# A change to a kernel

A Trainium2 kernel in raw Bass. Each change is traced through the code before it is run; then its result is given, and at the end why.

## The inputs

From the reference program:

~~~python
kernel_name = 'mk_adj_resnorm_d1_adj_128_269211'
_drawn_inputs = setup_inputs
def setup_inputs(seed: int = 0):
    np.random.seed(seed)
    _w = jnp.asarray
    def _rec_inputs():
        import jax
        import jax.numpy as jnp
        _gk = jax.random.key(seed)
        x = -9.806e-05 + 1 * jax.random.normal(jax.random.fold_in(_gk, 1), (8192, 128), jnp.float32)
        _a = jax.random.bernoulli(jax.random.fold_in(_gk, 2), 0.00390625, (8192, 8192))
        _a = jnp.logical_or(_a, jnp.eye(8192, dtype=bool))
        _af = _a.astype(jnp.float32)
        _af = _af * jax.random.uniform(jax.random.fold_in(_gk, 3), (8192, 8192), jnp.float32, 0.05, 1)
        adj = _af
        return x, adj
    x, adj = _rec_inputs()
    def _L0_gnn_setup():
        import jax, jax.numpy as jnp
        import numpy as np
        def _lap_mul(A, x):
            d = 1.0 / jnp.sqrt(jnp.sum(A, axis=-1))
            return d[:, None] * (A @ (d[:, None] * x))
        key = jax.random.key(seed)
        k1, k2, k3, k4, k5, k6 = jax.random.split(key, 6)
        N, D_IN, D_OUT = (4096, 128, 128)
        x = jax.random.normal(k1, (N, D_IN), dtype=jnp.float32)
        A = jax.random.uniform(k2, (N, N), dtype=jnp.float32)
        s1 = 1.0 / np.sqrt(D_IN)
        W1 = jax.random.uniform(k3, (D_IN, D_OUT), minval=-s1, maxval=s1, dtype=jnp.float32)
        b1 = jax.random.uniform(k4, (D_OUT,), minval=-s1, maxval=s1, dtype=jnp.float32)
        W2 = jax.random.uniform(k5, (D_IN, D_OUT), minval=-s1, maxval=s1, dtype=jnp.float32)
        b2 = jax.random.uniform(k6, (D_OUT,), minval=-s1, maxval=s1, dtype=jnp.float32)
        return {'x': x, 'A': A, 'W1': W1, 'b1': b1, 'W2': W2, 'b2': b2, 'sigma': 1, 'k': 4}
    _L0_gnn_all = _L0_gnn_setup()
    _L0_gnn_in = {k: v for k, v in _L0_gnn_all.items() if k in ('W1', 'b1', 'W2', 'b2', )}
    del _L0_gnn_all
    return {
        "x": x,
        "adj": adj,
        "L0_gnn_W1": _L0_gnn_in["W1"],
        "L0_gnn_b1": _L0_gnn_in["b1"],
        "L0_gnn_W2": _L0_gnn_in["W2"],
        "L0_gnn_b2": _L0_gnn_in["b2"],
    }
def setup_inputs(seed=0):
    import zlib
    import numpy as np
    out = dict(_drawn_inputs(seed))
    spreads = {}
    factors = {}
    for name, (base, spread) in spreads.items():
        noise = np.random.default_rng([zlib.crc32(name.encode()), seed]).standard_normal(out[name].shape)
        drawn = base * np.exp(spread * noise) if base else spread * noise
        out[name] = jnp.asarray(drawn.astype(out[name].dtype))
    for name, factor in factors.items():
        out[name] = (out[name] * factor).astype(out[name].dtype)
    return out
~~~

## The kernel

This version passes the check below. Parts that the changes do not touch are left out, as marked.

~~~python
import itertools
import numpy as np
import concourse.bass as bass
from concourse import mybir
from contextlib import ExitStack
F32 = mybir.dt.float32
F32R = mybir.dt.float32r
U32 = mybir.dt.uint32
ALU = mybir.AluOpType
ACT = mybir.ActivationFunctionType
AX = mybir.AxisListType.X
N, D, P = 8192, 128, 128
T = N // P
BC = 512
# ... lines 15 to 18 left out
G = T // GT
HB = 9
EC = 2 * BC
NE = N // EC
# ... lines 23 to 42 left out
FIN = (0, 1, 9, 2, 10, 3, 11, 4, 5, 12, 6, 7, 13, 8, 14, 15)
# ... lines 44 to 46 left out
PT = 2
PIECE = PT * BC
PIECES = GT // PT
RAW, SPLIT, BANKS = 4, 3, 2
# ... lines 51 to 53 left out
ON_POOL = tuple(k for k in range(HB * (GT // 2)) if k % 3 == 2 or 31 <= k)
# ... lines 55 to 103 left out
def build(nc, x, at, W1, b1, W2, b2, consts, out, xs_dram, xh_dram, xl_dram, acc_dram):
# ... lines 105 to 124 left out
            if n >= n_one and now[k] < n_one and k in X_FROM:
                return n_one + SLOTS_B + 1
            return left(now[k]) if now[k] < n_one else now[k] + 3
        return min((free_at(k), k) for k in may)[1]
    for n in range(n_one + len(two)):
        if n < n_one - STREAM_END:
            k = next_slot(n, [*range(SLOTS_A), *(k for k, b in SLOTS_Y.items() if left(n) <= B * (b + 1)),
                              *(k for k, b in X_FROM.items() if left(n) <= B * b)])
        elif n < n_one:
            k = next_slot(n, SLOTS_END)
        else:
            k = next_slot(n, [*range(SLOTS_B), *range(SLOTS_A, SLOTS_A + SLOTS_X)])
        slot_of.append(k)
        before_of.append(now[k])
        uses[k] += 1
        turn_of.append(16 * uses[k])
        now[k] = n
    last_in = {}
    for n in range(n_one):
        last_in[slot_of[n]] = n
    ctx = ExitStack()
    with ctx:
        top_of = {"next": -(-nc.sbuf_base // 64) * 64}
        def sb(name, shape, dt=F32, at=None):
            if at is None:
                at = top_of["next"]
                top_of["next"] += -(-int(np.prod(shape[1:])) * 4 // 64) * 64
            top_of[name] = at
            return nc.alloc_sbuf_tensor_at(name, shape, dt, offset=at)
        def sem(name):
            return ctx.enter_context(nc.semaphore(name))
        R1 = sb("R1", [P, 2 * N])
        R2 = sb("R2", [P, N])
        ring = sb("ring", [P, SLOTS_B, TB, BC])
        zh = sb("zh", [P, N], F32R)
        zl = sb("zl", [P, N], F32R)
        sqn = sb("sqn", [P, 2, BC], F32R)
        sel = sb("sel", [P, SQH, P], F32R)
# ... lines 163 to 170 stand in the diff
        rowsum = sb("rowsum", [P, T])
        dsc = sb("dsc", [P, T])
        sq = sb("sq", [P, T])
        d2s = sb("d2s", [P, T])
        sval_t = sb("sval_t", [P, T * KNN])
        tiny = sb("tiny", [P, 5, GT])
        xs = R1[:, 0:N].rearrange("p (t d) -> p t d", d=D)
        cache = sb("cache", [P, SLOTS_A - SLOTS_2, TB, BC], at=top_of["zh"])
        slots_a = [ring[:, k] for k in range(SLOTS_B)]
        slots_a += [R1[:, N + k * SLOT:N + (k + 1) * SLOT].rearrange("p (k c) -> p k c", c=BC) for k in range(2)]
        slots_a += [cache[:, k] for k in range(SLOTS_A - SLOTS_2)]
        slots_a += [R1[:, k * SLOT:(k + 1) * SLOT].rearrange("p (k c) -> p k c", c=BC) for k in (2, 3)]
        slots_a += [R2[:, b * BC:b * BC + SLOT].rearrange("p (k c) -> p k c", c=BC) for b in SLOTS_Y.values()]
        total = R1[:, N + 2 * SLOT:N + 3 * SLOT]
        tmp = R1[:, 2 * N - SLOT:2 * N]
        half = tmp[:, 0:2 * BC]
        part = tmp[:, 3 * BC:4 * BC]
        e_raw = tmp[:, 0:SQH * P]
        y = tmp[:, 0:BC]
        zn = tmp[:, BC:2 * BC].rearrange("p (j d) -> p j d", j=TB)
        window = tmp[:, 2 * BC:2 * BC + WIN]
        junk = tmp[:, 2 * BC + 256:2 * BC + 256 + P]
        z2 = tmp[:, 3 * BC:4 * BC]
        score = [R1[:, 0:N], R1[:, N:2 * N]]
        raw = [ring[:, :].rearrange("p s k c -> p (s k c)")[:, i * PIECE:(i + 1) * PIECE]
               .rearrange("p (k c) -> p k c", k=PT) for i in range(RAW)]
# ... lines 197 to 202 stand in the diff
        sq_row = {c: R2[:, i * EC:(i + 1) * EC].rearrange("p (b c) -> p b c", b=2) for i, c in enumerate(SEEDED[:-1])}
        over_sq = sb("over_sq", [P, 2, 2, BC], at=top_of["sqn"])
        sq_row[SEEDED[-1]] = over_sq[:, :, 1]
        at_ = [max(HB * BC, (len(SEEDED) - 1) * EC)]
        def cut(n):
            at_[0] += n
            return R2[:, at_[0] - n:at_[0]]
        xg = cut(GT * D).rearrange("p (j d) -> p j d", j=GT)
        flush = cut(BC)
        top = cut(GT * TOP).rearrange("p (j m) -> p j m", j=GT)
        place = cut(GT * TOP).bitcast(U32).rearrange("p (j m) -> p j m", j=GT)
        pairs = cut(GT * 2).rearrange("p (j m) -> p j m", j=GT)
        dist = cut(GT * KNN).rearrange("p (j m) -> p j m", j=GT)
        near = cut(GT * KNN).rearrange("p (j m) -> p j m", j=GT)
        sval = sval_t[:, :].rearrange("p (t m) -> p t m", t=T)
        sidx = cut(T * KNN).bitcast(U32).rearrange("p (t m) -> p t m", t=T)
        assert at_[0] + GT * D <= N
        xgl = sb("xgl", [P, GT, D], F32R, at=top_of["R2"] + 4 * at_[0])
        xsh = sb("xsh", [P, T, D], F32R, at=top_of["zh"])
        xsl = sb("xsl", [P, T, D], F32R, at=top_of["zl"])
        over1 = top_of["R1"] + 4 * N
        ah_2 = [sb(f"ah_2{k}", [P, TB, BC], F32R, at=over1 + k * SLOT * 4) for k in range(2)]
        al_2 = [sb(f"al_2{k}", [P, TB, BC], F32R, at=top_of["R1"] + k * SLOT * 4) for k in range(2)]
        x_last = sb("x_last", [P, 2, 2, TB, D], F32R, at=over1 + 2 * SLOT * 4)
        def half_of_xs(part, q):
            if q >= B - 2:
                return x_last[:, q - (B - 2), part]
            return (xsh, xsl)[part][:, q * TB:(q + 1) * TB]
        spare = R2[:, (B - 1) * BC:B * BC]
        raw_t = [R1[:, k * SLOT:(k + 1) * SLOT].rearrange("p (k c) -> p k c", c=BC) for k in range(3)]
        for name, where in (("raw_sq", top_of["sqn"]), ("raw_z", top_of["zl"] + 3 * SLOT * 4),
                            ("raw_ring", top_of["ring"] + 3 * SLOT * 4)):
            raw_t.append(sb(name, [P, TB, BC], at=where)[:, :, :])
        def low_tile(t):
            return xsl[:, t] if t < (G - 2) * GT else xsh[:, t + GT]
        ah_t = [sb(f"ah_t{k}", [P, TB, BC], F32R, at=top_of["ring"] + k * SLOT * 4) for k in range(2)]
        al_t = [sb("al_t0", [P, TB, BC], F32R, at=top_of["ring"] + 2 * SLOT * 4),
                sb("al_t1", [P, TB, BC], F32R, at=top_of["R1"] + 3 * SLOT * 4)]
# ... lines 241 to 244 left out
        gx = [cut1(TB * KNN * D).rearrange("p (j m d) -> p j m d", j=TB, m=KNN) for _ in range(2)]
# ... lines 246 to 249 left out
        small = sb("small", [P, 2 * TB * (6 + 2 + 1 + 1)])
# ... lines 251 to 258 left out
        PS = ctx.enter_context(nc.psum_tensor("PS", [P, 8, BC], F32))
# ... lines 260 to 281 left out
        zt = sem("zt")
        z2_ok = sem("z2_ok")
        zl_ok = sem("zl_ok")
        sqs = sem("sqs")
        sqn_ok = sem("sqn_ok")
        dve = sem("dve")
        dve3 = sem("dve3")
        dve4 = sem("dve4")
        act1 = sem("act1")
        st_ok = sem("st_ok")
        gram = sem("gram")
        copied = sem("copied")
        placed = sem("placed")
        dist_ok = sem("dist_ok")
        near_ok = sem("near_ok")
        act3 = sem("act3")
        r2_ok = sem("r2_ok")
        root2_ok = sem("root2_ok")
        s_xn = sem("s_xn")
        xg_ok = sem("xg_ok")
        s_xg = sem("s_xg")
        s_xg_last = sem("s_xg_last")
        sq_rows = sem("sq_rows")
        sq_row_ok = sem("sq_row_ok")
        seeded = sem("seeded")
        ah_read = sem("ah_read")
        rounded_pool = sem("rounded_pool")
        s_acc = sem("s_acc")
        s_acc_in = [sem(f"s_acc_in{k}") for k in range(len(ACC_AT))]
        ld_b = [sem(f"ld_b{s}") for s in range(RAW)]
        prodb = sem("prodb")
        flushed = sem("flushed")
        s_split = sem("s_split")
        s_xs = [sem(f"s_xs{k}") for k in range(G - 1)]
        ld_t = [sem(f"ld_t{k}") for k in range(RAW_T)]
        rounded = sem("rounded")
        rest = sem("rest")
# ... lines 319 to 324 stand in the diff
        recip_ok = sem("recip_ok")
        xg_scaled = sem("xg_scaled")
        rnd_t = sem("rnd_t")
        al_pool = sem("al_pool")
        al_dve = sem("al_dve")
        prod_t = sem("prod_t")
        light_ok = sem("light_ok")
        s_gx = [[sem(f"s_gx{k}_{j}") for j in range(TB)] for k in range(2)]
        wt_ok = sem("wt_ok")
        gs_ok = sem("gs_ok")
        u_ok = sem("u_ok")
        yf_light = sem("yf_light")
        yf_heavy = sem("yf_heavy")
        v_ok = sem("v_ok")
        s_xb = [sem(f"s_xb{k}") for k in range(2)]
        var_ok = sem("var_ok")
        std_ok = sem("std_ok")
        shift_ok = sem("shift_ok")
        out_ok = sem("out_ok")
        s_out = [sem(f"s_out{k}") for k in range(2)]
        block = ctx.enter_context(nc.Block())
        class Link:
            def __init__(self, eng, own, base):
                self.eng, self.own, self.base, self.n = eng, own, base, 0
            def __call__(self, ins):
                self.n += 1
                ins.then_inc(self.own, 1)
                self.eng.wait_ge(self.own, self.base + self.n)
        def hold(eng):
            eng.sem_inc(gate, 1)
        def bcast(ap, n):
            return ap.unsqueeze(len(ap.shape)).to_broadcast(list(ap.shape) + [n])
        def refine(link, eng, r, y0, a, y1):
            link(eng.tensor_tensor(a, y0, y0, ALU.mult))
            link(eng.tensor_tensor(a, a, r, ALU.mult))
            hold(eng)
            link(eng.tensor_scalar(a, a, -0.5, 1.5, ALU.mult, ALU.add))
# ... lines 362 to 375 left out
        assert max(prod_at[r, q] for r, q in flat if q < 2 * TB) <= prod_at[B - 1, 2 * TB - 1]
# ... lines 377 to 389 left out
        def rounds(k):
            return sum(i in ON_POOL for i in range(k))
        def wait_rounded(eng, g, k):
            if k in ON_POOL:
                eng.wait_ge(rounded_pool, rounds(NP) * g + rounds(k) + 1)
            else:
                eng.wait_ge(rounded, (NP - rounds(NP)) * g + k - rounds(k) + 1)
        def is_first(n):
            return isinstance(n, int) and n == 0
        n_light = [sum(b in LIGHTS for b in FIN[:f + 1]) for f in range(B)]
        n_heavy = [f + 1 - n_light[f] for f in range(B)]
        plain = [h >= LAST for b, h in tail]
        halved = [u for u in range(len(tail)) if not plain[u]]
        place_of = {u: n for n, u in enumerate(halved)}
        def wait_rest(eng, u, part_=RESTS - 1):
            if place_of[u] < BY_POOL:
                eng.wait_ge(al_pool, place_of[u] + 1)
            else:
                eng.wait_ge(al_dve, RESTS * (place_of[u] - BY_POOL) + part_ + 1)
        def wait_halves_free(eng, u):
            if place_of[u] >= 2:
                eng.wait_ge(prod_t, halved[place_of[u] - 2] + 1)
        def wait_yf(eng, f):
            if FIN[f] in LIGHTS:
                eng.wait_ge(yf_light, n_light[f])
            else:
                eng.wait_ge(yf_heavy, n_heavy[f])
        NP, LATE, LATE_IN, GAP = HB * PIECES, 10, 18, 5
        early, late = NP - LATE, LATE
        turn = [[[] for _ in range(NE)] for _ in range(GT)]
        for k in range(late):
            at_k = (2 * k + 1) * LATE_IN // (2 * late)
            turn[at_k // NE][at_k % NE].append((2, early + k))
        for k in range(early):
            at_k = 2 * NE + GAP + ((k + 1) * ((GT - 2) * NE - GAP) - 1) // early
            turn[at_k // NE][at_k % NE].append((1, k))
        turn_last = [[[bk for bk in cell if bk[0] == 2] for cell in row] for row in turn]
        for k in range(NP):
            at_k = 2 * NE + GAP + ((k + 1) * ((GT - 2) * NE - GAP) - 1) // NP
            turn_last[at_k // NE][at_k % NE].append((1, k))
        def is_last(g):
            return isinstance(g, int) and g == G - 1
# ... lines 432 to 437 stand in the diff
                u = at[k - PREP_BACK] + PREP_ON if k >= PREP_BACK else at[NP + k - PREP_BACK] + PREP_ON - GT * NE
                back = 1 + u // (GT * NE)
                cells[u // NE % GT][u % NE].append((back, k))
            return cells
        at_late = {early + k: GT * NE + (2 * k + 1) * LATE_IN // (2 * late) for k in range(late)}
        at_of = {**{k: 2 * NE + GAP + ((k + 1) * ((GT - 2) * NE - GAP) - 1) // early for k in range(early)}, **at_late}
        at_last = {k: 2 * NE + GAP + ((k + 1) * ((GT - 2) * NE - GAP) - 1) // NP for k in range(NP)}
        prep = prepared(at_of)
        prep_last = [[[bk for bk in cell if bk[0] == 2] for cell in row] for row in prep]
        for k in range(NP):
            u = at_last[k - PREP_BACK] + PREP_ON if k >= PREP_BACK else at_late[NP + k - PREP_BACK] + PREP_ON - GT * NE
            u = min(u, GT * NE - 1)
            prep_last[u // NE][u % NE].append((1, k))
        def prepared_at(g, j, c):
            table = prep_last if isinstance(g, int) and g == G - 1 else prep
            return [(back, k) for back, k in table[j][c] if not isinstance(g, int) or g >= back]
        @block.sync
        def _(sp):
            sp.dma_start(ident[:, :], consts[:, C_ID:C_ID + P]).then_inc(s_const, 16)
            sp.dma_start(e_raw, consts[:, C_E:C_E + SQH * P]).then_inc(s_const, 16)
            sp.dma_start(window, consts[:, C_WIN:C_WIN + WIN]).then_inc(s_const, 16)
            sp.dma_start(masks[:, :], consts[:, C_MASK:C_MASK + 2]).then_inc(s_const, 16)
            sp.dma_start(w1[:, :], W1).then_inc(s_const, 16)
            sp.dma_start(w2[:, :], W2).then_inc(s_const, 16)
            sp.dma_start(b1r[:, :], b1.partition_broadcast(P)).then_inc(s_const, 16)
            sp.dma_start(b2r[:, :], b2.partition_broadcast(P)).then_inc(s_const, 16)
            for n, (b, q) in enumerate(one + two):
                m = before_of[n]
                if m is not None and m >= n_one:
                    sp.wait_ge(al_ok, m - n_one + 1)
                elif n >= n_one and slot_of[n] in X_FROM:
                    sp.wait_ge(prod1, len(flat))
                    sp.wait_ge(xl_ok, len(halves))
                elif m is not None:
                    sp.wait_ge(rows_added, (B - 1) * (m // B) + max(m % B, 1))
                    if one[m] in prod_at:
                        sp.wait_ge(prod1, prod_at[one[m]])
                sp.dma_start(slots_a[slot_of[n]], at[b, q]).then_inc(ld_a[slot_of[n]], 16)
# ... lines 476 to 483 left out
            sp.dma_start(xg, x[:, 0:GT]).then_inc(s_xn, 16)
            def group_loads(g, first):
                for k in range(NP):
                    ib, p = k // PIECES, k % PIECES
                    if not first or k >= RAW:
                        sp.wait_ge(prodb, g * NP + (k - RAW + 1))
                    half = p % (TB // PT) * PT
                    src = at[ib, bass.ds(g * (GT // TB) + p // (TB // PT), 1), :, half:half + PT, :]
                    sp.dma_start(raw[k % RAW], src.rearrange("o p k c -> p (o k) c")).then_inc(ld_b[k % RAW], 16)
                    if k == FIRST_LOADS - 1:
                        sp.wait_ge(xg_ok, g + 1)
                        dst = xs_dram[bass.ds(g * GT * P, GT * P)]
                        sp.dma_start(dst.rearrange("(t p) d -> p t d", p=P), xg).then_inc(s_xg, 16)
# ... lines 497 to 501 left out
                        sp.dma_start(xg, x[:, bass.ds((g + 1) * GT, GT)]).then_inc(s_xn, 16)
# ... lines 503 to 505 left out
            def load_t(u):
# ... lines 507 to 509 left out
                elif u >= RAW_T:
                    wait_rest(sp, u - RAW_T)
                sp.dma_start(raw_t[u % RAW_T], at[b, h]).then_inc(ld_t[u % RAW_T], 16)
# ... lines 513 to 528 left out
            sp.wait_ge(prodb, NP * (G - 1))
# ... lines 530 to 543 left out
        def _(pe):
# ... lines 545 to 558 left out
            def row_sums(b):
# ... lines 560 to 562 left out
                for j in range(TB):
                    i = pe.matmul(PS[:, YB, j:j + 1], part[:, j * P:(j + 1) * P], ones[:, :], start=True, stop=True)
# ... lines 565 to 574 left out
            def z_raw(pi):
# ... lines 576 to 579 left out
                for j in range(TB):
                    i = pe.matmul(PS[:, 4, j * P:(j + 1) * P], y[:, j * P:(j + 1) * P], w1[:, :],
# ... lines 582 to 600 left out
            assert made[B - 2] == len(two) - 1
            for n, (b, q) in enumerate(two):
                first, last = n == last_quad[b] - ends_of[b], n == last_quad[b] - 1
                bank = PS[:, bank_2[b]]
# ... lines 605 to 610 left out
                for k in range(TB):
                    pe.matmul(bank, half_of_xs(0, q)[:, k], ah_2[n % 2][:, k], start=first and k == 0, stop=False)
                    pe.matmul(bank, half_of_xs(1, q)[:, k], ah_2[n % 2][:, k], start=False, stop=False)
                pe.wait_ge(al_ok, n + 1)
                for k in range(TB):
                    i = pe.matmul(bank, half_of_xs(0, q)[:, k], al_2[n % 2][:, k],
# ... lines 617 to 625 left out
            def scores(g, j, c, first):
                par = j % 2
                if c == 0:
                    pe.wait_ge(st_ok, 2 * (GT * g + j) + 2)
                if first and j == 0:
                    pe.wait_ge(z2_ok, min(B, 2 * c + 4))
                    pe.wait_ge(zl_ok, min(B, 2 * c + 4))
                on_seed = is_seeded(first, j, c)
                if first and j == PLAIN_TILES and c == 0:
                    pe.wait_ge(sq_row_ok, len(SEEDED))
                if on_seed:
                    pe.wait_ge(seeded, len(SEEDED) * (GT * g + j - PLAIN_TILES) + c - SEEDED[-1] + 1)
                elif not (first and j == 0):
                    pe.wait_ge(copied, NE * (GT * g + j) + (c - 2 if c >= 3 else (-1, 0, -2)[c]))
                elif c >= 2:
                    pe.wait_ge(copied, c - 1)
                for h in range(2):
                    cc = 2 * c + h
                    bank = pair(first, j, c)[:, h]
                    cols = slice(cc * BC, (cc + 1) * BC)
                    pe.matmul(bank, zst[:, par, 0], zh[:, cols], start=not on_seed, stop=False, skip_group_check=True)
                    pe.matmul(bank, zst[:, par, 0], zl[:, cols], start=False, stop=False, skip_group_check=True)
                    i = pe.matmul(bank, zst[:, par, 1], zh[:, cols], start=False, stop=on_seed, skip_group_check=True)
                if not on_seed:
                    if first and j == 0 and c % (NE // 2) == 0:
                        pe.wait_ge(sqn_ok, 1 + c // (NE // 2))
                    for h in range(2):
                        cc = 2 * c + h
                        i = pe.matmul(pair(first, j, c)[:, h], sel[:, cc % SQH], sqn[:, cc // SQH], start=False,
                                      stop=True, skip_group_check=True)
                i.then_inc(gram, 1)
            def squares_row(i):
                c = SEEDED[i]
                before = [k for k in range(i) if SEEDED[k] % 3 == c % 3]
                if before:
                    pe.wait_ge(sq_row_ok, before[-1] + 1)
                else:
                    pe.wait_ge(copied, PLAIN_TILES * NE)
                for h in range(2):
                    cc = 2 * c + h
# ... lines 666 to 678 stand in the diff
                for kk in range(PT):
                    t = p * PT + kk
                    pe.matmul(bank, xgh[:, t], ah[:, s, kk], start=p == 0 and kk == 0, stop=False)
                    i = pe.matmul(bank, xgl[:, t], ah[:, s, kk], start=False, stop=False)
                i.then_inc(ah_read, 1)
                if k == NP - 1:
                    second_half(g, k)
            def second_half(g, k):
                ib, p = k // PIECES, k % PIECES
                pe.wait_ge(rest, NP * g + k + 1)
                for kk in range(PT):
                    i = pe.matmul(PS[:, 4 + ib % BANKS], xgh[:, p * PT + kk], al[:, k % RAW, kk], start=False,
                                  stop=p == PIECES - 1 and kk == PT - 1)
                i.then_inc(prodb, 1)
            def group_pe(g):
                for j in range(GT):
                    for c in range(NE):
                        scores(g, j, c, is_first(g))
                        if is_first(g) and (j, c) == (0, 0):
                            z_raw(B - 1)
                            z_transposed(B - 2)
                            squares(B - 3)
                        if is_first(g) and (j, c) == (0, 1):
                            z_transposed(B - 1)
                            squares(B - 2)
                        if is_first(g) and (j, c) == (0, 2):
                            squares(B - 1)
                        if is_first(g) and (j, c) == (PLAIN_TILES - 1, NE - 1):
                            for i in range(len(SEEDED)):
                                squares_row(i)
                        for back, k in pieces_at(g, j, c):
                            piece(g - back, k)
            pe.wait_ge(y_saved, B)
            for g in (0, 1, 2):
                group_pe(g)
            with pe.Fori(3, G - 1) as g:
                group_pe(g)
            group_pe(G - 1)
            pe.wait_ge(copied, NE * T)
            pe.wait_ge(flushed, HB * (G - 1))
            def quad(u):
                b, h = tail[u]
                light = b in LIGHTS
                bank = PS[:, 2 + b % 2] if light else PS[:, (b - HB) % 2]
# ... lines 723 to 727 left out
                if plain[u]:
                    pe.wait_ge(xg_ok, G)
                    pe.wait_ge(ld_t[u % RAW_T], 16 * (u // RAW_T + 1))
                    for k in range(TB):
                        i = pe.matmul(bank, xg[:, (h * TB + k) % GT], raw_t[u % RAW_T][:, k],
# ... lines 733 to 738 left out
                for k in range(TB):
                    t = h * TB + k
                    pe.matmul(bank, xsh[:, t], ah_t[n % 2][:, k], start=first and k == 0, stop=False)
                    pe.matmul(bank, low_tile(t), ah_t[n % 2][:, k], start=False, stop=False)
                for k in range(TB):
                    if k % (TB // RESTS) == 0:
                        wait_rest(pe, u, k * RESTS // TB)
                    i = pe.matmul(bank, xsh[:, h * TB + k], al_t[n % 2][:, k], start=False, stop=False)
                i.then_inc(prod_t, 1)
            def gathered(f):
                light = FIN[f] in LIGHTS
                bank = PS[:, 4 + f % 2] if light else PS[:, (FIN[f] - HB) % 2]
# ... lines 751 to 753 left out
                for j in range(TB):
                    i = pe.matmul(bank[:, j * P:(j + 1) * P], gs[f % 2][:, j], ident[:, :],
# ... lines 756 to 774 left out
        def _(act):
            saved = 0
            def high_half(q):
# ... lines 778 to 782 left out
                act.activation(half_of_xs(0, q), xs[:, q * TB:(q + 1) * TB], ACT.Copy).then_inc(xh_ok, 1)
            def round_2(n):
# ... lines 785 to 789 left out
                act.activation(ah_2[n % 2][:, :, :], slots_a[slot_of[n_one + n]], ACT.Copy).then_inc(rnd_2, 1)
            for b in range(B):
# ... lines 792 to 801 left out
                while saved < B and all(q <= b for r, q in flat if r == saved):
# ... lines 803 to 806 left out
                    act.activation(R2[:, saved * BC:(saved + 1) * BC], PS[:, saved % YB], ACT.Copy)\
# ... lines 808 to 819 left out
            def z_split(pi):
                b = blocks2[pi]
                act.wait_ge(zt, pi + 1)
                act.activation(zh[:, b * BC:(b + 1) * BC], PS[:, 5], ACT.Copy)
# ... lines 824 to 844 left out
            def round_piece(g, k):
                turns = (NP // RAW) * g + k // RAW + 1
                n = NP * g + k
                act.wait_ge(ld_b[k % RAW], 16 * turns)
                if not (isinstance(g, int) and n < SPLIT):
                    act.wait_ge(ah_read, n - SPLIT + 1)
                    act.wait_ge(rest, n - SPLIT + 1)
                act.activation(ah[:, k % SPLIT], raw[k % RAW], ACT.Copy).then_inc(rounded, 1)
            def flush_unit(g, ib):
                act.wait_ge(prodb, PIECES * (HB * g + ib + 1))
                if not (isinstance(g, int) and g == 0 and ib == 0):
                    act.wait_ge(s_acc, 16 * (HB * g + ib))
                act.activation(flush, PS[:, 4 + ib % BANKS], ACT.Copy).then_inc(flushed, 1)
            def copy_squares(i):
                act.wait_ge(y_ok, B)
                act.wait_ge(sq_rows, i + 1)
                act.activation(sq_row[SEEDED[i]], pair(False, 0, SEEDED[i]), ACT.Copy).then_inc(sq_row_ok, 1)
            def seed(c):
                act.activation(pair(False, 0, c), sq_row[c], ACT.Copy).then_inc(seeded, 1)
            def group_act(g):
                first = isinstance(g, int) and g == 0
                for j in range(GT):
                    for c in range(NE):
                        if c == 0 and not (first and j < 2):
                            act.wait_ge(placed, GT * g + j - 1)
                        if c == 0 and first and j == 0:
                            act.wait_ge(prod2, len(two))
                            act.wait_ge(xl_ok, len(halves))
                        if c == 0 and first and j == 1:
                            act.wait_ge(sqs, B)
                        act.wait_ge(gram, NE * (GT * g + j) + c + 1)
                        act.activation(score[j % 2][:, c * EC:(c + 1) * EC].rearrange("p (b c) -> p b c", b=2),
                                       pair(first, j, c), ACT.Copy).then_inc(copied, 1)
                        if first and (j, c) == (PLAIN_TILES - 1, NE - 1):
                            for i in range(len(SEEDED)):
                                copy_squares(i)
                            act.wait_ge(sq_row_ok, len(SEEDED))
                            seed(SEEDED[-1])
                        if first and (j, c) == (0, 0):
                            z_split(B - 2)
                            z_squares(B - 1)
                        if first and (j, c) == (0, 1):
                            z_split(B - 1)
                        if not first and (j, c) == (1, 3):
                            s_of_distances(g - 1)
                        if not first and (j, c) == (1, 6):
                            root_of_sums(g - 1)
                        if c + 3 in SEEDED and not (first and j < PLAIN_TILES):
                            act.wait_ge(copied, NE * (GT * g + j) + c + 1)
                            seed(c + 3)
                        last = is_last(g) and j == GT - 1
                        if c == SEEDED[-1] + 3 and not (first and j < PLAIN_TILES) and not last:
# ... lines 897 to 903 stand in the diff
                        for back, k in pieces_at(g, j, c):
                            if k and k % PIECES == 0:
                                flush_unit(g - back, k // PIECES - 1)
            group_act(0)
            for g in (1, 2):
                group_act(g)
            with act.Fori(3, G - 1) as g:
                group_act(g)
            group_act(G - 1)
            flush_unit(G - 2, HB - 1)
            act.wait_ge(prodb, NP * (G - 1))
            def round_t(u):
                act.wait_ge(ld_t[u % RAW_T], 16 * (u // RAW_T + 1))
                wait_halves_free(act, u)
                act.activation(ah_t[place_of[u] % 2][:, :, :], raw_t[u % RAW_T], ACT.Copy).then_inc(rnd_t, 1)
            def load_xb(f):
                if f >= 2:
                    act.wait_ge(out_ok, f - 1)
                act.dma_start(xb[f % 2], x[:, FIN[f] * TB:(FIN[f] + 1) * TB]).then_inc(s_xb[f % 2], 16)
            def weigh(f, j):
                act.wait_ge(s_gx[f % 2][j], 16 * KNN * (f // 2 + 1))
                t = FIN[f] * TB + j
                for m in range(KNN):
                    i = act.activation(gx[f % 2][:, j, m], gx[f % 2][:, j, m], ACT.Copy, scale=sval[:, t, m:m + 1])
                i.then_inc(wt_ok, 1)
            def heavy_y(f):
                act.wait_ge(u_ok, f + 1)
                if f >= 2:
                    act.wait_ge(v_ok, f - 1)
                act.activation(yf[f % 2], PS[:, (FIN[f] - HB) % 2], ACT.Copy).then_inc(yf_heavy, 1)
            def root_var(f):
                act.wait_ge(var_ok, f + 1)
                act.activation(rstd[f % 2], mv[f % 2][:, :, 1], ACT.Sqrt).then_inc(std_ok, 1)
            def normalize(f):
                act.wait_ge(shift_ok, f + 1)
                if f >= 2:
                    act.wait_ge(s_out[f % 2], 16 * (f // 2))
                for j in range(TB):
# ... lines 942 to 974 left out
        def _(pool):
            def stationary(g, j, first):
                if not (first and j < 2):
                    pool.wait_ge(gram, NE * (GT * g + j - 1))
                    hold(pool)
# ... lines 980 to 982 left out
            def add_unit(g, ib):
                pool.wait_ge(flushed, HB * g + ib + 1)
                hold(pool)
# ... lines 986 to 989 left out
            def rest_of_piece(g, k):
                n = NP * g + k
                if k in ON_POOL:
                    pool.wait_ge(ld_b[k % RAW], 16 * ((NP // RAW) * g + k // RAW + 1))
                    hold(pool)
                    if not (isinstance(g, int) and n < SPLIT):
                        pool.wait_ge(ah_read, n - SPLIT + 1)
                        hold(pool)
                        pool.wait_ge(rest, n - SPLIT + 1)
                        hold(pool)
                    pool.tensor_copy(ah[:, k % SPLIT], raw[k % RAW]).then_inc(rounded_pool, 1)
                wait_rounded(pool, g, k)
                pool.tensor_tensor(al[:, k % RAW], raw[k % RAW], ah[:, k % SPLIT].bitcast(F32), ALU.subtract)\
                    .then_inc(rest, 1)
            def take_first(g):
                if not is_first(g):
                    pool.wait_ge(near_ok, g)
                    hold(pool)
                pool.wait_ge(placed, GT * g + 1)
                hold(pool)
                pool.tensor_scalar(dist[:, 0:1], top[:, 0:1, 0:KNN], -2.0, None, ALU.mult)
                pool.tensor_copy(sidx[:, bass.ds(g * GT, 1)], place[:, 0:1, 0:KNN]).then_inc(taken, 1)
            def take_others(g):
                lk = Link(pool, pool3, CHAIN * g)
                pool.wait_ge(taken, g + 1)
                hold(pool)
                pool.wait_ge(placed, GT * (g + 1))
                hold(pool)
                lk(pool.tensor_scalar(dist[:, 1:GT], top[:, 1:GT, 0:KNN], -2.0, None, ALU.mult))
                hold(pool)
                lk(pool.tensor_tensor(dist, dist, bcast(sq[:, bass.ds(g * GT, GT)], KNN), ALU.add))
                hold(pool)
                pool.tensor_scalar(dist, dist, 0.0, D2_EPS, ALU.max, ALU.add).then_inc(dist_ok, 1)
                pool.tensor_copy(sidx[:, bass.ds(g * GT + 1, GT - 1)], place[:, 1:GT, 0:KNN]).then_inc(idx_ok, 1)
            def near_sums(g):
# ... lines 1025 to 1027 left out
                hold(pool)
                lk(pool.tensor_tensor(pairs, near[:, :, 0:2], near[:, :, 2:4], ALU.add))
                hold(pool)
                lk(pool.tensor_tensor(tiny[:, 2], pairs[:, :, 0], pairs[:, :, 1], ALU.add))
                hold(pool)
# ... lines 1033 to 1035 left out
                hold(pool)
            def scale_of_rows(g):
                lk = Link(pool, pool3, CHAIN * g + 4)
                pool.wait_ge(recip_ok, g + 1)
                hold(pool)
                refine(lk, pool, tiny[:, 0], tiny[:, 3], tiny[:, 2], tiny[:, 4])
                hold(pool)
                lk(pool.tensor_copy(d2s[:, bass.ds(g * GT, GT)], tiny[:, 4]))
                assert 4 + lk.n == CHAIN
                pool.sem_inc(d2_ok, 1)
            def scale_xg(g):
                pool.wait_ge(s_xn, 16 * (g + 1))
                hold(pool)
                pool.wait_ge(d2_ok, g + 1)
                hold(pool)
                pool.tensor_tensor(xg, xg, bcast(tiny[:, 4], D), ALU.mult).then_inc(xg_scaled, 1)
            def high_of_xg(g):
                if not is_first(g):
                    pool.wait_ge(prodb, NP * g)
                    hold(pool)
                    pool.wait_ge(s_split, 32 * g)
                    hold(pool)
                pool.wait_ge(xg_scaled, g + 1)
                hold(pool)
                pool.tensor_copy(xgh[:, 0:PT], xg[:, 0:PT]).then_inc(xgh_ok, 1)
                pool.wait_ge(xgh_ok, 2 * g + 1)
                hold(pool)
                pool.tensor_tensor(xgl[:, 0:PT], xg[:, 0:PT], xgh[:, 0:PT].bitcast(F32), ALU.subtract)\
                    .then_inc(xg_first, 1)
                pool.tensor_copy(xgh[:, PT:GT], xg[:, PT:GT]).then_inc(xgh_ok, 1)
            def low_of_xg(g):
                pool.wait_ge(xgh_ok, 2 * g + 2)
                hold(pool)
                pool.tensor_tensor(xgl[:, PT:GT], xg[:, PT:GT], xgh[:, PT:GT].bitcast(F32), ALU.subtract)\
                    .then_inc(xg_ok, 1)
            def group_pool(g):
                first = isinstance(g, int) and g == 0
                for j in range(GT):
                    if j < GT - 1:
                        stationary(g, j + 1, first)
                    elif not (isinstance(g, int) and g == G - 1):
                        stationary(g + 1, 0, False)
                    for c in range(NE):
                        if not first and (j, c) == (1, 1):
                            take_others(g - 1)
                        if not first and (j, c) == (1, 4):
                            near_sums(g - 1)
                        if not first and (j, c) == (2, 0):
                            scale_of_rows(g - 1)
                        if (j, c) == (3, 0) and not is_last(g):
                            take_first(g)
                        if not first and (j, c) == (2, 0):
# ... lines 1088 to 1099 stand in the diff
            pool.wait_ge(z2_ok, 2 + GT // TB)
            pool.wait_ge(zl_ok, 2 + GT // TB)
            stationary(0, 0, True)
            group_pool(0)
            for g in (1, 2):
                group_pool(g)
            with pool.Fori(3, G - 1) as g:
                group_pool(g)
            group_pool(G - 1)
            add_unit(G - 2, HB - 1)
            for u in range(BY_POOL):
                pool.wait_ge(rnd_t, u + 1)
                pool.tensor_tensor(al_t[u % 2][:, :, :], raw_t[u % RAW_T], ah_t[u % 2][:, :, :].bitcast(F32),
                                   ALU.subtract).then_inc(al_pool, 1)
            pool.wait_ge(xg_ok, G)
            dst = xs_dram[(G - 1) * GT * P:G * GT * P]
            pool.dma_start(dst.rearrange("(t p) d -> p t d", p=P), xg).then_inc(s_xg_last, 16)
            pool.wait_ge(idx_ok, G)
            pool.wait_ge(s_xg, 16 * (G - 1))
            pool.wait_ge(s_xg_last, 16)
            for f in range(B):
                for j in range(TB):
                    if f >= 2:
                        pool.wait_ge(gs_ok, TB * (f - 2) + j + 1)
                    for m in range(KNN):
                        pool.indirect_dma_start(
                            gx[f % 2][:, j, m], None, xs_dram,
                            bass.IndirectOffsetOnAxis(ap=sidx[:, FIN[f] * TB + j, m:m + 1], axis=0))\
                            .then_inc(s_gx[f % 2][j], 16)
        @block.vector
        def _(v):
            link = Link(v, dve, 0)
            v.memset(ones[:, :], 1.0).then_inc(dve, 1)
            link.n += 1
            v.wait_ge(s_const, 16 * 8)
            link(v.tensor_copy(sel[:, :, :].rearrange("p k m -> p (k m)"), e_raw))
            v.sem_inc(const_ok, 1)
# ... lines 1137 to 1153 left out
            def scale_xs(b):
# ... lines 1155 to 1159 left out
                v.tensor_tensor(xs[:, cols], xs[:, cols], bcast(dsc[:, cols], D), ALU.mult).then_inc(xs_ok, 1)
# ... lines 1161 to 1193 left out
            def make_z(pi):
# ... lines 1195 to 1199 left out
                for j in range(TB):
                    t = b * TB + j
                    i = v.scalar_tensor_tensor(zn[:, j], PS[:, 4, j * P:(j + 1) * P], dsc[:, t:t + 1], b1r[:, :],
# ... lines 1203 to 1218 left out
            def squares_split(h, step):
# ... lines 1220 to 1226 left out
                if step == 3:
                    link(v.scalar_tensor_tensor(sqn[:, h], sqn[:, h].bitcast(F32), masks[:, 0:1], spare,
                                                ALU.mult, ALU.add))
                    v.sem_inc(sqn_ok, 1)
            squares_at = made[blocks2.index(SQH - 1)] + 8
            assert squares_at + 3 < len(two)
# ... lines 1233 to 1251 left out
            def find(g, j):
                v.wait_ge(copied, NE * (GT * g + j + 1))
                hold(v)
                if not is_first(g) and j < 2:
                    v.wait_ge((taken, idx_ok)[j], g)
                    hold(v)
                if not is_first(g) and j == 1:
                    v.wait_ge(root2_ok, g)
                    hold(v)
# ... lines 1261 to 1263 left out
                hold(v)
# ... lines 1265 to 1284 left out
            def scale_last_xg(g):
                v.wait_ge(s_xn, 16 * (g + 1))
                v.tensor_tensor(xg, xg, bcast(tiny[:, 4], D), ALU.mult).then_inc(xg_ok, 1)
# ... lines 1288 to 1320 left out
            def add_bias(f):
                v.wait_ge(s_xb[f % 2], 16 * (f // 2 + 1))
                lt(v.tensor_tensor(xb[f % 2], xb[f % 2], b2r[:, :].unsqueeze(1).to_broadcast([P, TB, D]), ALU.add))
# ... lines 1324 to 1373 left out
def kernel(x, adj, L0_gnn_W1, L0_gnn_b1, L0_gnn_W2, L0_gnn_b2):
# ... lines 1375 to 1377 left out
    at = np.ascontiguousarray(adj.reshape(B, BC, T // TB, TB, P).transpose(0, 2, 4, 3, 1))
    arrays = {
        "x": np.ascontiguousarray(np.asarray(x).reshape(T, P, D).transpose(1, 0, 2)), "at": at,
# ... lines 1381 to 1386 left out
    out = nc.dram_tensor("out", (P, T, D), F32, kind="ExternalOutput").ap()
    xs_dram = nc.dram_tensor("xs_dram", (N, D), F32, kind="Internal").ap()
    xh_dram, xl_dram = (nc.dram_tensor(n, (G, P, GT, D), F32, kind="Internal").ap() for n in ("xh_dram", "xl_dram"))
# ... lines 1390 to 1392 left out
    return np.ascontiguousarray(r.results[0]["out"].reshape(P, T, D).transpose(1, 0, 2)).reshape(N, D)
~~~

## The check

Each version is built for the chip and then run in the instruction-level simulator with its race detector on. The run must end, and the outputs must be finite and agree with the reference within bounds. A version can fail by a data race, a semaphore race, a deadlock, NaN or inf, wrong values, a read of memory that it has not written, or a refusal by the build. The simulator fills memory that was never written with NaN and refuses most reads of bytes that still belong to an earlier tile.

## Change 1, to the kernel above

~~~diff
--- before.py
+++ after.py
@@ -163,8 +163,8 @@
         zst = sb("zst", [P, 2, 2, P], F32R)
         ident = sb("ident", [P, P])
         w1 = sb("w1", [P, D])
+        b1r = sb("b1r", [P, D])
         w2 = sb("w2", [P, D])
-        b1r = sb("b1r", [P, D])
         b2r = sb("b2r", [P, D])
         masks = sb("masks", [P, 2])
         ones = sb("ones", [P, 1])
@@ -197,6 +197,9 @@
         over = top_of["ring"] + RAW * PIECE * 4
         ah = sb("ah", [P, SPLIT, PT, BC], F32R, at=over)
         al = sb("al", [P, RAW, PT, BC], F32R, at=top_of["ring"])
+        passed = sb("passed", [P, 4])
+        x_plain = sb("x_plain", [P, PT, D], at=top_of["w1"])
+        assert top_of["b1r"] == top_of["w1"] + D * 4
         xgh = sb("xgh", [P, GT, D], F32R, at=over + SPLIT * PIECE * 4)
         assert over + SPLIT * PIECE * 4 + GT * D * 4 <= top_of["ring"] + SLOTS_B * SLOT * 4
         acc = R2[:, 0:HB * BC]
@@ -319,6 +322,7 @@
         idx_ok = sem("idx_ok")
         xgh_ok = sem("xgh_ok")
         xg_first = sem("xg_first")
+        x_plain_ok = sem("x_plain_ok")
         d2_ok = sem("d2_ok")
         pool3 = sem("pool3")
         taken = sem("taken")
@@ -432,6 +436,8 @@
         def pieces_at(g, j, c):
             table = turn_last if isinstance(g, int) and g == G - 1 else turn
             return [(back, k) for back, k in table[j][c] if not isinstance(g, int) or g >= back]
+        def is_plain(g, k):
+            return isinstance(g, int) and g == G - 2 and k % PIECES == 0
         def prepared(at):
             cells = [[[] for _ in range(NE)] for _ in range(GT)]
             for k in range(NP):
@@ -666,13 +672,20 @@
                     m = pe.matmul(pair(False, 0, c)[:, h], sel[:, cc % SQH], sqn[:, cc // SQH], start=True, stop=True)
                 m.then_inc(sq_rows, 1)
             def piece(g, k):
-                if k:
+                if k and not is_plain(g, k - 1):
                     second_half(g, k - 1)
                 ib, p, s = k // PIECES, k % PIECES, k % SPLIT
                 bank = PS[:, 4 + ib % BANKS]
                 if p == 0:
                     if not (isinstance(g, int) and g == 0 and ib < BANKS):
                         pe.wait_ge(flushed, HB * g + max(ib - BANKS + 1, 0))
+                if is_plain(g, k):
+                    pe.wait_ge(x_plain_ok, 1)
+                    pe.wait_ge(ld_b[k % RAW], 16 * ((NP // RAW) * g + k // RAW + 1))
+                    for kk in range(PT):
+                        i = pe.matmul(bank, x_plain[:, kk], raw[k % RAW][:, kk], start=kk == 0, stop=False)
+                        i.then_inc((ah_read, prodb)[kk], 1)
+                    return
                 if ib == 0 and p < 2:
                     pe.wait_ge((xg_first, xg_ok)[p], g + 1)
                 wait_rounded(pe, g, k)
@@ -897,7 +910,9 @@
                             act.wait_ge(copied, NE * (GT * g + j) + c + 1)
                             seed(SEEDED[-1])
                         for back, k in prepared_at(g, j, c):
-                            if k not in ON_POOL:
+                            if k not in ON_POOL and is_plain(g - back, k):
+                                act.activation(passed[:, 0:1], ones[:, :], ACT.Copy).then_inc(rounded, 1)
+                            elif k not in ON_POOL:
                                 round_piece(g - back, k)
                         if (j, c) == (2, 3) and not (isinstance(g, int) and g < 2):
                             flush_unit(g - 2, HB - 1)
@@ -1088,12 +1103,19 @@
                             scale_xg(g - 1)
                         if not first and (j, c) == (2, 2):
                             high_of_xg(g - 1)
+                        if is_last(g) and (j, c) == (2, 2):
+                            pool.tensor_copy(x_plain[:, :, :], xg[:, 0:PT]).then_inc(x_plain_ok, 1)
                         if not first and (j, c) == (2, 2):
                             low_of_xg(g - 1)
                         if (j, c) == (2, 3) and not (isinstance(g, int) and g < 2):
                             add_unit(g - 2, HB - 1)
                         for back, k in prepared_at(g, j, c):
-                            rest_of_piece(g - back, k)
+                            if is_plain(g - back, k):
+                                if k in ON_POOL:
+                                    pool.tensor_copy(passed[:, 1:2], ones[:, :]).then_inc(rounded_pool, 1)
+                                pool.tensor_copy(passed[:, 2:3], ones[:, :]).then_inc(rest, 1)
+                            else:
+                                rest_of_piece(g - back, k)
                         for back, k in pieces_at(g, j, c):
                             if k and k % PIECES == 0:
                                 add_unit(g - back, k // PIECES - 1)
~~~

### Trace

1. The hunks in order.
 a. `b1r` moves between `w1` and `w2`; no bytes added.
 b. New `passed` [P,4] from the running top. New `x_plain` [P,PT,D] F32 laid over `w1` and `b1r`, with an assert.
 c. New semaphore `x_plain_ok`.
 d. `is_plain(g, k)`: g is an int equal to G-2 and k is a multiple of PIECES.
 e. `piece`: skips `second_half` after a plain piece. A plain piece multiplies `x_plain` by `raw` into banks 4 and 5, incrementing `ah_read`, then `prodb`.
 f. ScalarE replaces `round_piece` by a one-column copy that increments `rounded`.
 g. GpSimd fills `x_plain` in the last group at (2,2), between `high_of_xg` and `low_of_xg`.
 h. GpSimd replaces `rest_of_piece` by one-column copies incrementing `rounded_pool` (if k is in ON_POOL) and `rest`.

2. Sizes. The GT line is left out, but `ON_POOL` ranges over `HB * (GT // 2)` with `31 <= k`, and `tiny` and the other printed uses fit GT = 8. Then G = 8, PIECES = 4, NP = 36 and NE = 8. Plain pieces are k = 0, 4, ..., 32 of group 6. They are reached only through `g - back` with g = 7, back = 1. Inside `Fori(3, G - 1)` g is no int, so nothing there is plain, and the group-5 pieces run with back = 2 are not plain either. All three engines apply the same predicate to the same (group, k).

3. Space. `x_plain` needs 2·128·4 = 1024 bytes per partition. `w1` is 512 bytes, a multiple of 64, so `b1r` follows directly and the assert holds. `passed` adds 64 bytes. With SLOTS_B = 4 (`raw_ring` sits at slot 3) and SQH = 8: R1 65536, R2 32768, ring 32768, zh and zl 65536, sqn and sel 8192, zst 2048, ident 512, four weight tiles 2048, masks and ones 128, four [P,T] tiles 1024, sval_t 1024, tiny 192, small 320, passed 64. That is 212160 bytes against the 212992 that the Trainium skill's SBUF page calls roughly usable. The base offset and most of lines 241 to 258 are not visible, so the sum is not exact. On printed lines the added 64 bytes fit.

4. Are `w1` and `b1r` dead when `x_plain` is written? The printed readers are `z_raw` on TensorE, last called as `z_raw(B - 1)` at (0,0) of group 0, and `make_z` on VectorE, whose result that phase needs. The write comes in group 7, after GpSimd's `pool.wait_ge(gram, NE * (GT * g + j - 1))` and `pool.wait_ge(placed, GT * g + 1)` of earlier groups, which TensorE and VectorE increment after those reads. The tail uses `w2` and `b2r`, which do not move under `x_plain`. Other tail readers in left-out lines cannot be checked. The printed ones are ordered.

5. What does `x_plain` hold? `high_of_xg(6)` waits `xg_scaled` at 7, so the copy reads `xg` after its scaling. A plain piece has p = 0, so the tiles wanted are t = kk = 0 and 1, exactly `xg[:, 0:PT]`. The partitions are copied one to one, so each Q7 core reads only its own partitions.

 Could the refill of `xg` overtake this read? SP does `sp.wait_ge(xg_ok, g + 1)` before storing `xg`, and the refill stands after that. `xg_ok` reaches 7 by the subtraction in `low_of_xg(6)`, issued behind the copy; each Q7 core takes its share in order, and the subtraction completes only when all eight are done. The read precedes the refill.

6. Does `pe.wait_ge(x_plain_ok, 1)` block for ever? In group 7, `turn_last` puts k = 0 at 16 + 5 + (43 - 1)//36 = 22, that is (2,6). GpSimd reaches (2,2) after `stationary(7, 3)`, which waits gram 8·(56 + 2): tiles 0 and 1 of the group. TensorE has finished those by (2,6). `high_of_xg` additionally waits `prodb` ≥ 216, the end of group 5, whose late pieces lie in group 7 at at_k = (2k+1)·18//20, at most 17, before 22. The last `second_half(5, 35)` is called inside its own piece, so it needs nothing from (2,6). The old code waited `xg_first` from this same place on GpSimd. No cycle arises.

7. The plain operands. `raw[0]` is F32, [128, 512] per kk; `x_plain[:, kk]` is F32 [128, 128]. The tail already multiplies `xg` by `raw_t` as F32 with F32, so the form is known to this kernel. The 512 output columns are one bank. `start=kk == 0` opens the unit; the later F32R halves use start only at p == 0, and p == 0 is always plain in group 6, so the sum opens once and closes in `second_half` of p = 3. Full fp32 products equal the split product to better precision.

8. Does `raw` stay intact? k is a multiple of 4 and RAW is 4, so the slot is always 0. TensorE waits `ld_b[0]` ≥ 16·(9·6 + k//4 + 1), at k = 0 16·55. `al[0]` shares those bytes, but `rest_of_piece` is skipped, so nobody overwrites them. SP reloads slot 0 for k + 4 after `prodb` ≥ 216 + k + 1. That increment hangs on the second plain matmul, and matmuls complete in program order, so both reads are over. The same wait means that no later load can feed the awaited `ld_b` value early.

9. The `prodb` count. k = 0: `prodb` goes 216 to 217. Piece 1 skips `second_half(6, 0)`. Piece 2 does `second_half(6, 1)`: 218; piece 3: 219. Piece 4 first does `second_half(6, 3)`: 220, then its own matmuls: 221. Piece 35 calls `second_half` for 34, then for itself: 252 = 36·7. `flush_unit(6, 0)` waits 4·(54 + 1) = 220, which means p = 3 is done. A plain piece of the next unit increments only after it, in another bank, behind its `flushed` wait.

10. The skipped waits. `xg_first` is not awaited by the plain k = 0; piece 1 waits `xg_ok` ≥ 7, and `xgh` tiles 2 and 3 are complete by then, as `low_of_xg` waits `xgh_ok`. Tiles 0 and 1 of `xgh` are not read by TensorE's pieces of group 6 at all.

11. `rounded`, `rounded_pool`, `rest`. Plain pieces 8, 20 and 32 are in ON_POOL; GpSimd counts those, and ScalarE counts 0, 4, 12, 16, 24, 28. Both increment in list order on their own queue. Piece 1 waits `rounded` at the group's base + 2, its own round following the plain increment. Could a premature `rest` release an `ah` slot? Round n waits `ah_read` and `rest` ≥ n - 2, and the increments of earlier pieces come first on their queues. If n - 3 is plain, the slot's last user was n - 6, which those counts cover. Piece 3 reuses slot 0 after plain 0: it waits `ah_read` ≥ 217, given by the first plain matmul. It holds.

12. New small operands. `ones` is written by VectorE's first `memset`, long before, with many waits between. ScalarE writes column 0 of `passed` and GpSimd columns 1 and 2; nobody reads them. All are F32 SBUF tiles, legal for both engines. The predicate runs once per build.

13. Weighing. No printed line gives a fault. The riskiest new access is GpSimd's write of `x_plain` over `w1` and `b1r`, closed by the `gram` and `placed` waits for earlier readers and by `x_plain_ok` for TensorE. What remains open is the exact space and an unseen late use of `w1` or `b1r`. The forecast is a pass.

Verdict before the run: it passes the check (chance of passing: 87 in 100).

### Result

The version passed the check. It also gave the right result on a Trainium2 chip.

## Why change 1 passed

A near version failed with a semaphore race:

~~~text
SemaphoreRace: Pool (I-15101) increments semaphore 206:rest from 220 to 221 and is not ordered after PE (I-7931)'s wait for it >= 219, which can be met by Pool (I-15094) (incremented it to 219) and also by this update: on hardware the wait may pass after either.
~~~

From that version to this one:

~~~diff
--- before.py
+++ after.py
@@ -198,4 +198,5 @@
         ah = sb("ah", [P, SPLIT, PT, BC], F32R, at=over)
         al = sb("al", [P, RAW, PT, BC], F32R, at=top_of["ring"])
+        passed = sb("passed", [P, 4])
         x_plain = sb("x_plain", [P, PT, D], at=top_of["w1"])
         assert top_of["b1r"] == top_of["w1"] + D * 4
@@ -911,5 +912,5 @@
                         for back, k in prepared_at(g, j, c):
                             if k not in ON_POOL and is_plain(g - back, k):
-                                act.sem_inc(rounded, 1)
+                                act.activation(passed[:, 0:1], ones[:, :], ACT.Copy).then_inc(rounded, 1)
                             elif k not in ON_POOL:
                                 round_piece(g - back, k)
@@ -1111,9 +1112,7 @@
                         for back, k in prepared_at(g, j, c):
                             if is_plain(g - back, k):
-                                pool.sem_inc(rest, 1)
-                                hold(pool)
                                 if k in ON_POOL:
-                                    pool.sem_inc(rounded_pool, 1)
-                                    hold(pool)
+                                    pool.tensor_copy(passed[:, 1:2], ones[:, :]).then_inc(rounded_pool, 1)
+                                pool.tensor_copy(passed[:, 2:3], ones[:, :]).then_inc(rest, 1)
                             else:
                                 rest_of_piece(g - back, k)
~~~

The easiest place to break is the `rest` count, because a plain piece drops the subtraction that carried that increment. TensorE meets it by value only: `pe.wait_ge(rest, NP * g + k + 1)`, for group 6 and k = 2, is ≥ 219.

In this version `pool.tensor_copy(passed[:, 2:3], ones[:, :]).then_inc(rest, 1)` puts the increment on a GpSimd engine instruction. It fires on completion, behind the subtractions ahead of it: each Q7 core takes its shares in order. So 221 cannot be counted before 219 and 220.

The near version used `pool.sem_inc(rest, 1)`, with no engine instruction under it. In the message I-15101 raises `rest` from 220 to 221, the value of plain piece 4; I-7931's wait for ≥ 219 fits `second_half(6, 2)`, and I-15094, which reached 219, is likely the subtraction of piece 2. Nothing orders the bare increment behind unfinished subtractions, so it could supply the count while `al[:, 2]` is incomplete.

The deciding rule is the Trainium skill's PSUM page: a sequencer-only increment waits for earlier instructions to be dispatched, not completed, so the increment belongs on the engine instruction. The message agrees. Before the change every `rest` increment sat on a `pool.tensor_tensor`. The passing version also ran correctly on the chip; no chip run of the near version is shown.

The trace in hindsight. The forecast was right. Step 11 decided it: "Both increment in list order on their own queue" is what makes the counts safe. It did not say that this holds because the increments ride on engine instructions, and step 12 noted only that nobody reads the columns of `passed`, not why the copies exist.

Recounted: 220 for `flush_unit(6, 0)`, 252 = 36·7, (2,6), 17, 16·55 and 212160 bytes all stand. Step 12's "The predicate runs once per build" is loose: `is_plain` is called for prepared and multiplied pieces on three engines while the kernel is built, and it is true for nine pieces; nothing depended on that sentence.

Step 2's GT and step 3's sum rested on left-out lines, as did step 4's late uses of `w1` and `b1r`. The pass and the right chip result settle the space, and that no such use spoiled the output.

To carry over. When a change drops an engine instruction but must keep its semaphore count, check that the replacement increment is attached to an instruction on the same engine and not to a bare `sem_inc`, which can run ahead of unfinished work that the same wait counts unless it is ordered after that wait or after the increments that the wait counted.
